# A change to a kernel

A Trainium2 kernel in raw Bass. Each change is traced through the code before it is run; then its result is given, and at the end why.

## The inputs

From the reference program:

~~~python
kernel_name = 'mk_decoder_preln_d2_seqx_r4_218c71'
~~~

The reference program's inputs, by name, type and shape:

~~~text
x: float32 [16, 256, 256]
ctx_1024: float32 [16, 256, 256]
fside_Bx1xSxS2_0: float32 [16, 1, 256, 256]
L0_attn_Wq: float32 [16, 256, 64]
L0_attn_Wk: float32 [16, 256, 64]
L0_attn_Wv: float32 [16, 256, 64]
L0_attn_Wo: float32 [16, 64, 256]
L0_attn_bq: float32 [16, 64]
L0_attn_bk: float32 [16, 64]
L0_attn_bv: float32 [16, 64]
L0_attn_bo: float32 [256]
L0_xattn_Wq: float32 [1024, 256]
L0_xattn_Wk: float32 [1024, 256]
L0_xattn_Wv: float32 [1024, 256]
L0_xattn_Wo: float32 [256, 1024]
L0_ffn_norm_weight: float32 [256]
L0_ffn_gate_w: float32 [8, 256]
L0_ffn_w1: float32 [8, 512, 256]
L0_ffn_b1: float32 [8, 512]
L0_ffn_w2: float32 [8, 256, 512]
L0_ffn_b2: float32 [8, 256]
L1_attn_w_qkv: float32 [768, 256]
L1_attn_w_out: float32 [256, 256]
L1_xattn_Wq: float32 [256, 256]
L1_xattn_bq: float32 [256]
L1_xattn_Wk: float32 [256, 256]
L1_xattn_bk: float32 [256]
L1_xattn_Wv: float32 [256, 256]
L1_xattn_bv: float32 [256]
L1_ffn_w_q: float32 [256, 512]
L1_ffn_w_k: float32 [256, 512]
L1_ffn_w_gate: float32 [256, 64]
L1_ffn_value_experts: float32 [8, 8, 256, 64]
L1_ffn_output_experts: float32 [8, 8, 64, 256]
~~~

## The kernel

This version passes the check below. Parts that the changes do not touch are left out, as marked.

~~~python
from contextlib import ExitStack
import concourse.bass as bass
from concourse import mybir
ALU = mybir.AluOpType
ACT = mybir.ActivationFunctionType
F32 = mybir.dt.float32
F32R = mybir.dt.float32r
U32 = mybir.dt.uint32
X = mybir.AxisListType.X
P = 128
D = 256
DC = D // P
S = 256
ST = S // P
# ... lines 15 to 20 stand in the diff
def late(g, n):
    return not isinstance(g, int) or g >= n
# ... lines 23 to 38 left out
    at = back % steps
# ... lines 40 to 47 left out
class Pieces:
    STAGES = 2
    def __init__(self, nc, ctx, tag, stage, list):
        self.stage, self.list = stage, list
        self.moved = [ctx.enter_context(nc.semaphore(f"{tag}_moved{n}")) for n in range(self.STAGES)]
        self.rounded = ctx.enter_context(nc.semaphore(f"{tag}_rounded"))
        self.split = ctx.enter_context(nc.semaphore(f"{tag}_split"))
    def load(self, eng, first, last):
        for n in range(first, min(last, len(self.list))):
            src = self.list[n][2]
            if n >= self.STAGES:
                eng.wait_ge(self.split, n - self.STAGES + 1)
            eng.dma_start(self.stage[:, n % self.STAGES, 0:src.shape[1]], src).then_inc(self.moved[n % self.STAGES], 16)
    def load_rest(self, eng):
        self.load(eng, self.STAGES, len(self.list))
        eng.wait_ge(self.split, len(self.list))
    def round(self, nc, act, first, last):
        for n in range(first, min(last, len(self.list))):
            high, _, src = self.list[n]
            act.wait_ge(self.moved[n % self.STAGES], 16 * (n // self.STAGES + 1))
            nc.scalar.copy(high, self.stage[:, n % self.STAGES, 0:src.shape[1]]).then_inc(self.rounded, 1)
    def rest(self, nc, dve, first, last):
        for n in range(first, min(last, len(self.list))):
            high, low, src = self.list[n]
            dve.wait_ge(self.rounded, n + 1)
            nc.vector.tensor_tensor(low, self.stage[:, n % self.STAGES, 0:src.shape[1]], high.bitcast(F32),
                                    ALU.subtract).then_inc(self.split, 1)
def product3(nc, out, stationary, moving, start, stop, **kw):
    (sh, sl), (mh, ml) = stationary, moving
# ... lines 77 to 86 stand in the diff
            nc.gpsimd.memset(c.ident[:], 0.0).then_inc(filled, 1)
            nc.gpsimd.memset(c.causal[:], 0.0).then_inc(filled, 1)
            nc.gpsimd.memset(c.causal_min[:], 0.0).then_inc(filled, 1)
            nc.gpsimd.memset(c.half[:], 64 ** -0.5).then_inc(filled, 1)
            nc.gpsimd.memset(c.head16[:], 0.25).then_inc(filled, 1)
            nc.gpsimd.memset(c.head16k[:], 1.0).then_inc(filled, 1)
            pool.wait_ge(filled, 6)
            nc.gpsimd.affine_select(out=c.ident[:], in_=c.ident[:], compare_op=ALU.not_equal, fill=1.0,
                                    base=0, pattern=[[-1, P]], channel_multiplier=1).then_inc(const_ready, 1)
            for mask, fill in ((c.causal, NEG_L0), (c.causal_min, NEG_MIN)):
                nc.gpsimd.affine_select(out=mask[:, P:], in_=mask[:, P:], compare_op=ALU.is_ge, fill=fill,
                                        base=0, pattern=[[-1, P]], channel_multiplier=1).then_inc(const_ready, 1)
            ready = 3
            for mask, width in ((c.half, 64), (c.head16, 16), (c.head16k, 16)):
                n = P // width
                nc.gpsimd.affine_select(out=mask[:], in_=mask[:], compare_op=ALU.is_ge, fill=0.0, base=0,
                                        pattern=[[-width, n]], channel_multiplier=1).then_inc(const_ready, 1)
                ready += 1
                pool.wait_ge(const_ready, ready)
                nc.gpsimd.affine_select(out=mask[:], in_=mask[:], compare_op=ALU.is_ge, fill=0.0, base=width - 1,
                                        pattern=[[width, n]], channel_multiplier=-1).then_inc(const_ready, 1)
                ready += 1
        @block.sync
        def _(sp):
# ... lines 111 to 125 stand in the diff
                nc.vector.tensor_reduce(half[:], heads[:].rearrange("p (r t) -> p t r", t=2), X, ALU.add)
def batch_stats(nc, dve, c, stats, b, bn=None, mv2=None):
    bn = c.bn if bn is None else bn
    mv2 = c.mv2 if mv2 is None else mv2
    if late(b, 1):
        dve.wait_ge(stats, 3 * b)
    dve.sem_inc(c.waited, 1)
    for i in range(ST):
        last = nc.vector.bn_stats(bn[:, i, :], c.x[:, bass.ds(b * ST + i, 1), :].rearrange("p a d -> p (a d)"))
    last.then_inc(stats, 1)
    dve.wait_ge(stats, 3 * b + 1)
    dve.sem_inc(c.waited, 1)
    for i in range(ST):
        last = nc.vector.bn_aggr(mv2[:, i, :], bn[:, i, :])
    last.then_inc(stats, 1)
    dve.wait_ge(stats, 3 * b + 2)
    nc.vector.tensor_scalar(c.mv[:, bass.ds(b * ST, ST), :].rearrange("p a d -> p (a d)"),
                            mv2[:].rearrange("p a d -> p (a d)"), 1.0, None, ALU.mult).then_inc(stats, 1)
# ... lines 144 to 150 stand in the diff
        def sem(name):
            c.spent.append(ctx.enter_context(nc.semaphore(f"{tag}_{name}")))
            return c.spent[-1]
# ... lines 154 to 159 stand in the diff
            mask_stage = sb("mask_stage", [P, ST, S])
            mask = sb("mask", [P, ST, S])
        if cross:
# ... lines 163 to 178 left out
        rstd_s = sem("rstd")
        xn_ready = sem("xn_ready")
# ... lines 181 to 206 left out
        stats = sem("stats")
        block = ctx.enter_context(nc.Block())
# ... lines 209 to 211 left out
        def _(sp):
            def context(b):
                if late(b, 1):
                    sp.wait_ge(ctx_ready, b)
                    sp.wait_ge(mask_ready, b)
                sp.dma_start(ctx_stage[:], c.dram["ctxT"][:, bass.ds(b, 1), :, :].rearrange("p a c s -> p (a c) s")).then_inc(ctx_in, 16)
                sp.dma_start(mask_stage[:], c.dram["mask"][:, bass.ds(b, 1), :, :].rearrange("p a c s -> p (a c) s")).then_inc(mask_in, 16)
            if cross:
                context(0)
            pieces.load_rest(sp)
            load_next(sp)
            if cross:
                with sp.Fori(1, B) as b:
                    context(b)
        @block.tensor
        def _(pe):
            part = lambda s, n: [t[:, s, n * D:(n + 1) * D] for t in w]
            def turn_x(b):
                pe.wait_ge(xn_ready, b + 1)
                if late(b, 1):
                    pe.wait_ge(q_ready, PAIRS * b)
# ... lines 233 to 237 left out
            def project(g, s, b):
                if s == 0:
                    pe.wait_ge(xnT_ready, b + 1)
# ... lines 241 to 247 stand in the diff
                last.then_inc(proj, 1)
                if s == 0 and cross:
                    pe.wait_ge(ctx_ready, b + 1)
                src = ctxT if cross else xnT
                if late(g, 1):
                    pe.wait_ge(v_ready, g)
                    if cross:
                        pe.wait_ge(k_ready, g)
# ... lines 256 to 261 stand in the diff
                last.then_inc(proj, 1)
# ... lines 263 to 309 left out
            def slot(b, s):
# ... lines 311 to 318 left out
                if at := lagged(b, s, 4, PAIRS):
                    values(at[0], at[1])
                if at := lagged(b, s, 5, PAIRS):
                    output(*at)
            turn_x(0)
            steps(pe, slot)
# ... lines 325 to 332 stand in the diff
                for i in range(ST):
                    n = b * ST + i
                    last = nc.vector.tensor_scalar(xn[:, i, :], c.x[:, bass.ds(n, 1), :].rearrange("p a d -> p (a d)"),
                                                   c.mv[:, bass.ds(n, 1), 0:1].rearrange("p a d -> p (a d)"),
                                                   rstd[:, bass.ds(n, 1)], ALU.subtract, ALU.mult)
                last.then_inc(xn_ready, 1)
# ... lines 339 to 360 left out
            def row_max(g, s, j):
# ... lines 362 to 365 left out
                for i in range(ST):
                    n = (i + 1) * P if causal else S
                    add = c.causal[:, (ST - 1 - i) * P:(ST - 1 - i) * P + n] if causal else mask[:, i, :]
# ... lines 369 to 371 left out
            def invert(g, s):
                dve.wait_ge(exped, 2 * g + 2)
                r = 2 * (s % 4)
                nc.vector.reciprocal(inv[:, r:r + 2, :], sums[:, r:r + 2, :]).then_inc(inverted, 1)
# ... lines 376 to 383 left out
            def rest_z(g, s):
# ... lines 385 to 387 left out
                if bias is not None:
                    nc.vector.scalar_tensor_tensor(zT[1][:, s % 2, :], z, bias["v"][:, s:s + 1], high,
                                                   ALU.add, ALU.subtract).then_inc(zT_ready, 1)
                else:
                    nc.vector.tensor_tensor(zT[1][:, s % 2, :], z, high, ALU.subtract).then_inc(zT_ready, 1)
            def rest_inputs(b):
# ... lines 394 to 403 stand in the diff
                nc.vector.tensor_tensor(xb, xb, ps_out[:], ALU.add).then_inc(out_read, 1)
            def add_bias(b):
                dve.wait_ge(out_read, b + 1)
                for i in range(ST):
                    xt = c.x[:, bass.ds(b * ST + i, 1), :].rearrange("p a d -> p (a d)")
                    last = nc.vector.tensor_tensor(xt, xt, bo[:], ALU.add)
                last.then_inc(biased, 1)
            def new_stats(b):
                if bo is not None:
# ... lines 413 to 415 left out
                batch_stats(nc, dve, c, stats, b)
            def slot(b, s):
# ... lines 418 to 425 stand in the diff
                if s == PAIRS - 1 and (not isinstance(b, int) or b + 1 < B):
                    rest_inputs(b + 1)
                if at := lagged(b, s, 1, PAIRS):
                    if at[1] == 0 and cross:
# ... lines 430 to 435 left out
                if s == 2 and (not isinstance(b, int) or b + 1 < B):
# ... lines 437 to 440 left out
                if late(b, 1) and s == 5 and bo is not None:
# ... lines 442 to 460 stand in the diff
                if cross:
                    act.wait_ge(ctx_in, 16 * b + 16)
                    if late(b, 1):
                        act.wait_ge(proj, 2 * PAIRS * b)
# ... lines 465 to 470 left out
            def take_kv(g, s):
# ... lines 472 to 476 left out
                else:
                    nc.scalar.activation(kT[:, s % 2, :], ps_kv[:, 0:S], ACT.Identity,
                                         bias=bias["k"][:, s:s + 1]).then_inc(k_ready, 1)
                if late(g, PAIRS):
                    act.wait_ge(z_done, g + 2 - s % 2 - PAIRS)
                nc.scalar.copy(v[:, s - s % 2:s - s % 2 + 2, s % 2, :],
                               ps_kv[:, S:2 * S].rearrange("p (n m) -> p n m", n=2)).then_inc(v_ready, 1)
            def take_z(g, s):
# ... lines 485 to 488 left out
                if bias is not None:
                    nc.scalar.activation(zT[0][:, s % 2, :], z, ACT.Identity, bias=bias["v"][:, s:s + 1]).then_inc(zT_round, 1)
# ... lines 491 to 511 left out
                    nc.scalar.copy(prT[:, r, :, :].rearrange("p t s -> p (t s)"), ps_t[j][:]).then_inc(prT_ready, 1)
            def slot(b, s):
# ... lines 514 to 521 stand in the diff
                if s == PAIRS - 1 and (not isinstance(b, int) or b + 1 < B):
                    take_xT(b + 1)
                if at := lagged(b, s, 3, PAIRS):
                    take_prT(at[0], at[1], 0)
                    take_prT(at[0], at[1], 1)
# ... lines 527 to 534 stand in the diff
    NT = -(-(TOPS * TILES + E - 1) // 4) * 4
    WORDS, PER = NT // 4, 4
    Q = TOPS * TILES
    RT, RR, RY = 4, 4, 3
    with ExitStack() as ctx:
        sb = lambda name, shape, dt=F32, room=ctx: room.enter_context(nc.sbuf_tensor(f"{tag}_{name}", shape, dt))
        ps = lambda name: ctx.enter_context(nc.psum_tensor(f"{tag}_{name}", [P, 512], F32))
        sem = lambda name: c.kept.enter_context(nc.semaphore(f"{tag}_{name}"))
        rstd = sb("rstd", [P, TILES])
# ... lines 544 to 547 left out
        wt, slot_at = c.wt, c.slot_at
# ... lines 549 to 565 left out
        zeros = run[0][:, 0:Q // 2, :].rearrange("p n e -> p (n e)")
# ... lines 567 to 590 left out
        root = sem("root")
        zeroed = sem("zeroed")
        cleared = sem("cleared")
# ... lines 594 to 600 left out
        made = sem("made")
# ... lines 602 to 621 left out
        xt = lambda n: c.x[:, n:n + 1, :].rearrange("p a d -> p (a d)")
        mean = lambda n: c.mv[:, n:n + 1, 0:1].rearrange("p a d -> p (a d)")
        flat = lambda ap: ap.rearrange("p a b -> p (a b)")
        def all_stored(eng):
            for k in range(RY):
                eng.wait_ge(y_out[k], 16 * len(range(k, NT, RY)))
        def owners(eng):
            eng.wait_ge(made, CHOICES)
# ... lines 630 to 633 left out
        block = ctx.enter_context(nc.Block())
        @block.sync
        def _(sp):
            pieces.load_rest(sp)
            load_next(sp)
            for k in range(RT):
                sp.wait_ge(scattered[k], 16 * TOPS * (TILES // RT))
            sp.wait_ge(cleared, 16)
            def load_rows(n):
                if n >= RR:
                    sp.wait_ge(xT_ps, n - RR + 1)
                sp.dma_start(rows[:, n % RR, :], c.slots[n]).then_inc(rows_in[n % RR], 16)
            def store_y(n):
                sp.wait_ge(y_ready, n + 1)
                sp.dma_start(c.y[n], y[:, n % RY, :]).then_inc(y_out[n % RY], 16)
            for n in range(NT + 8):
                if n < NT:
                    load_rows(n)
                if n >= 8:
                    store_y(n - 8)
            all_stored(sp)
        @block.gpsimd
# ... lines 656 to 664 stand in the diff
                           allow_small_or_imprecise_dtypes=True).then_inc(made_pool, 1)
            nc.gpsimd.iota(tile_no[:], pattern=[[1, NT], [0, E - 1]], base=0, channel_multiplier=0,
                           allow_small_or_imprecise_dtypes=True).then_inc(made_pool, 1)
            for k in range(PER):
                nc.gpsimd.memset(power[:, :, k:k + 1], float(16 ** k)).then_inc(made_pool, 1)
            nc.gpsimd.memset(run[1][:, 0:Q // 2, :], 0.0).then_inc(made_pool, 1)
            for n in range(2):
                nc.gpsimd.memset(ends[n][:, 0:4], 0.0).then_inc(made_pool, 1)
            nc.gpsimd.memset(ones_f, 1.0).then_inc(made_pool, 1)
# ... lines 674 to 679 stand in the diff
            pool.wait_ge(made, CHOICES)
            for n in range(TILES):
                pool.wait_ge(again, n + 1)
                for r in range(TOPS):
                    pool.indirect_dma_start(c.slots.rearrange("n p d -> (n p) d"),
                                            bass.IndirectOffsetOnAxis(ap=slot_at[:, r, n:n + 1], axis=0),
                                            t[:, n % RT, :], None).then_inc(scattered[n % RT], 16)
            for n in range(NT):
                pool.wait_ge(gelu_done, n + 1)
                if n >= 2:
                    pool.wait_ge(y_ps, n - 1)
                nc.gpsimd.tensor_copy(hT[0][:, n % 2], h[:, n % 2]).then_inc(h_round, 1)
        @block.tensor
        def _(pe):
# ... lines 694 to 703 left out
            def gates(b):
                pe.wait_ge(tT_ready, b + 1)
                if b == 0:
                    pe.wait_ge(pieces.split, 1)
# ... lines 708 to 965 left out
def small_heads(nc, c, tag, w_qk, w_v, load_next, softmax, bq=None, bk=None, bv=None, w_out=None):
    TOPS = 2
# ... lines 968 to 974 left out
    with ExitStack() as ctx:
        sb = lambda name, shape: ctx.enter_context(nc.sbuf_tensor(f"{tag}_{name}", shape, F32))
        ps = lambda name: ctx.enter_context(nc.psum_tensor(f"{tag}_{name}", [P, 512], F32))
        def sem(name):
            s = ctx.enter_context(nc.semaphore(f"{tag}_{name}"))
            if not softmax:
                c.spent_l1.append(s)
            return s
        rstd = sb("rstd", [P, TILES])
# ... lines 984 to 987 left out
        split = sb("split", [P, 2, S])
# ... lines 989 to 999 left out
        else:
            low = sb("low", [P, 2 * S])
            keep = sb("keep", [P, 3 * P])
            o_all = sb("o_all", [P, ST, D])
            oT = sb("oT", [P, DC, S])
            fetched = sb("fetched", [P, ST, TOPS, D])
# ... lines 1006 to 1011 stand in the diff
        ps_t = [ps("ps_t0"), ps("ps_t1")]
        ps_back = ps_z[:, S:2 * S] if softmax else ps_t[1][:, 0:S]
        root = sem("root")
        if not softmax:
            gathered = [sem(f"gathered{i}") for i in range(ST)]
            weighted = sem("weighted")
            half_sum = sem("half_sum")
            summed = sem("summed")
# ... lines 1020 to 1022 left out
        xn_ready = sem("xn_ready")
# ... lines 1024 to 1034 left out
        keep_made = sem("keep_made")
# ... lines 1036 to 1051 left out
        stats = sem("stats")
        block = ctx.enter_context(nc.Block())
        @block.sync
        def _(sp):
            if not softmax:
                load_next(sp)
            else:
                def batch(b):
                    if late(b, 1):
                        sp.wait_ge(ctx_ready, b)
                    sp.dma_start(ctx_stage[:], c.dram["ctxT"][:, bass.ds(b, 1), :, :].rearrange("p a c s -> p (a c) s")).then_inc(ctx_in, 16)
                def store_x(b):
                    sp.wait_ge(added, STEPS * b + STEPS)
                    sp.dma_start(c.mid[bass.ds(b, 1)].rearrange("b p i d -> p (b i) d"),
                                 c.x[:, bass.ds(b * ST, ST), :]).then_inc(c.mid_out, 16)
                batch(0)
                load_next(sp)
                batch(1)
                with sp.Fori(2, B) as b:
                    batch(b)
                    store_x(b - 2)
                store_x(B - 2)
                store_x(B - 1)
                sp.wait_ge(c.mid_out, 16 * B)
# ... lines 1076 to 1087 stand in the diff
                            pool.wait_ge(summed, ST * (b - 1) + i + 1)
                        for r in range(TOPS):
                            pool.indirect_dma_start(fetched[:, i, r, :], None, c.y.rearrange("n p d -> (n p) d"),
                                                    bass.IndirectOffsetOnAxis(ap=c.slot_at[:, r, b * ST + i:b * ST + i + 1], axis=0)
                                                    ).then_inc(gathered[i], 16)
                def add_experts(b):
                    for i in range(ST):
                        n = b * ST + i
                        xt = c.x[:, n, :]
                        pool.wait_ge(gathered[i], 16 * TOPS * (b + 1))
# ... lines 1098 to 1109 stand in the diff
            @block.gpsimd
            def _(pool):
# ... lines 1112 to 1119 left out
                def apart(g, s, b):
# ... lines 1121 to 1124 left out
                    nc.gpsimd.tensor_scalar(split[:, s % 2, :], qk[:, s // 2, 0, :], c.half16[:, s % 2:s % 2 + 1], None,
                                            ALU.mult).then_inc(split_ready, 1)
# ... lines 1127 to 1274 left out
        def _(dve):
# ... lines 1276 to 1278 left out
            if softmax:
                dve.wait_ge(root, 1)
# ... lines 1281 to 1289 stand in the diff
            def invert(b):
                at = rstd[:, bass.ds(b * ST, ST)]
                dve.wait_ge(rooted, b + 1)
                nc.vector.reciprocal(at, at).then_inc(inverted, 1)
            def normalise(b):
# ... lines 1295 to 1303 left out
                last.then_inc(xn_ready, 1)
            def features(g, s, b):
# ... lines 1306 to 1309 left out
                nc.vector.scalar_tensor_tensor(qk[:, s // 2].rearrange("p w s -> p (w s)"), ps_p[:], 0.0, low[:],
                                               ALU.max, ALU.add).then_inc(qk_ready, 1)
# ... lines 1312 to 1359 left out
            def add_output(b):
                dve.wait_ge(out_ps, b + 1)
                xb = c.x[:, bass.ds(b * ST, ST), :].rearrange("p a d -> p (a d)")
                nc.vector.tensor_tensor(xb, xb, ps_t[0][:], ALU.add).then_inc(added, 1)
            def new_stats(b):
                dve.wait_ge(added, STEPS * b + STEPS if softmax else b + 1)
                batch_stats(nc, dve, c, stats, b)
            def slot(b, s):
# ... lines 1368 to 1399 left out
                if s == 1 and (not isinstance(b, int) or b + 1 < B):
                    if not softmax:
# ... lines 1402 to 1410 stand in the diff
                new_stats(B - 1)
        @block.scalar
        def _(act):
            if softmax:
                nc.scalar.activation(rstd[:], c.mv[:, :, 1:2].rearrange("p a d -> p (a d)"), ACT.Sqrt,
                                     bias=c.eps[:]).then_inc(root, 1)
            c.wait_weights(act, tag)
            def take_root(b):
                act.wait_ge(stats_in, 3 * b + 3)
                nc.scalar.activation(rstd[:, bass.ds(b * ST, ST)],
                                     c.mv[:, bass.ds(b * ST, ST), 1:2].rearrange("p a d -> p (a d)"), ACT.Sqrt,
                                     bias=c.eps[:]).then_inc(rooted, 1)
# ... lines 1423 to 1426 left out
            def take_qk(g, s, b):
# ... lines 1428 to 1430 left out
                if softmax:
# ... lines 1432 to 1434 left out
                    for w, bias in enumerate((bq, bk)):
                        last = nc.scalar.activation(qk[:, s // 2, w, :], ps_p[:, w * S:(w + 1) * S], ACT.Identity,
                                                    bias=bias[:, s // 2:s // 2 + 1])
# ... lines 1438 to 1445 left out
            def apart(g, s, b):
# ... lines 1447 to 1449 left out
                nc.scalar.mul(split[:, s % 2, :], qk[:, s // 2, 1, :], c.half16k[:, s % 2:s % 2 + 1]).then_inc(split_ready, 1)
# ... lines 1451 to 1472 left out
            def slot(b, s):
# ... lines 1474 to 1494 left out
                if not softmax and s == 0 and (not isinstance(b, int) or b + 1 < B):
                    take_root(b + 1)
                if w_out is not None and (at := lagged(b, s, B_LAG + 1, STEPS)) and at[1] == STEPS - 1:
                    act.wait_ge(oT_ps, at[2] + 1)
                    if late(at[2], 1):
# ... lines 1500 to 1512 stand in the diff
        sb = lambda name, shape, dt=F32: ctx.enter_context(nc.sbuf_tensor(f"{tag}_{name}", shape, dt))
        ps = lambda name: ctx.enter_context(nc.psum_tensor(f"{tag}_{name}", [P, 512], F32))
        sem = lambda name: ctx.enter_context(nc.semaphore(f"{tag}_{name}"))
        qk_round = sem("qk_round")
        qk_split = sem("qk_split")
        rstd = sb("rstd", [P, TILES])
# ... lines 1519 to 1548 left out
        root = sem("root")
        xn_ready = sem("xn_ready")
# ... lines 1551 to 1554 left out
        gate_ps = sem("gate_ps")
        gate_exp = sem("gate_exp")
# ... lines 1557 to 1562 stand in the diff
        proj = sem("proj")
        q_ready = sem("q_ready")
# ... lines 1565 to 1580 left out
        x_in = sem("x_in")
# ... lines 1582 to 1585 left out
        MADE = 8
        sel = pr[:].rearrange("p r n -> p (r n)")[:, 0:E * P].rearrange("p (e j m) -> p e j m", e=E, j=2)
        block = ctx.enter_context(nc.Block())
        @block.sync
        def _(sp):
            mid = lambda b: c.mid[bass.ds(b, 1)].rearrange("b p i d -> p (b i) d")
            def load_xn(b):
                if late(b, 1):
                    sp.wait_ge(xnT_ps, b)
                sp.dma_start(xn[:], mid(b)).then_inc(x_in, 16)
            def load_sum(b):
                if late(b, 1):
                    sp.wait_ge(stored, 16 * b)
                sp.dma_start(x_sum[:], mid(b)).then_inc(sum_in, 16)
            def store(b):
                sp.wait_ge(added, b + 1)
# ... lines 1602 to 1611 stand in the diff
                load_xn(b + 1)
                store(b - 2)
                load_sum(b - 1)
            for b in range(B - 3, B - 1):
                store(b)
                load_sum(b + 1)
            store(B - 1)
# ... lines 1619 to 1626 stand in the diff
            nc.gpsimd.affine_select(out=sel, in_=sel, compare_op=ALU.not_equal, fill=1.0, base=0,
                                    pattern=[[-1, E], [-E, 2], [0, 64]], channel_multiplier=1).then_inc(made, 1)
            for s in range(STEPS):
                nc.gpsimd.tensor_copy(oneT[:, s, :], one[:].rearrange("p i s n -> p (i s n)")).then_inc(made, 1)
            pool.wait_ge(made, 3)
# ... lines 1632 to 1638 stand in the diff
                    pe.wait_ge(q_ready, STEPS * b)
                    pe.wait_ge(maxed, 2 * STEPS * b - 2)
# ... lines 1641 to 1721 left out
                last.then_inc(one_ps, 1)
            def spread_one(g, s, k, b, batches):
# ... lines 1724 to 1729 stand in the diff
                    last = nc.tensor.matmul(ps_g[:, n * S:(n + 1) * S], spread[:, 2 * k + n].rearrange("p j m -> p (j m)"),
                                            oneT[:, s, :], start=True, stop=True)
                last.then_inc(spread_ps, 1)
            def output(g, s, k, b):
# ... lines 1734 to 1736 left out
                if not late(b, 1) and k % 2 == 0:
                    pe.wait_ge(pieces.split, HEADS + 2 * s + k // 2 + 1)
# ... lines 1739 to 1745 left out
            def slot(b, s):
# ... lines 1747 to 1768 left out
                    output(four[0], four[1], K - 1, four[2])
# ... lines 1770 to 1783 stand in the diff
                    n = b * ST + i
                    last = nc.vector.tensor_scalar(xn[:, i, :], xn[:, i, :],
                                                   c.mv[:, bass.ds(n, 1), 0:1].rearrange("p a d -> p (a d)"),
                                                   rstd[:, bass.ds(n, 1)], ALU.subtract, ALU.mult)
                last.then_inc(xn_ready, 1)
# ... lines 1789 to 1874 left out
            def add_to_x(b):
# ... lines 1876 to 1878 left out
                nc.vector.tensor_tensor(xb, xb, ps_out[:], ALU.add).then_inc(added, 1)
            def slot(b, s):
# ... lines 1881 to 1908 left out
                if not late(b, 2):
                    n = 2 * (STEPS * b + s) + AHEAD
                    pieces.rest(nc, dve, n, n + 2)
                if not late(b, WHOLE) and b == WHOLE - 1 and s >= 2:
                    for n in range(2 * s - 4, 2 * s - 2):
                        dve.wait_ge(qk_round, n + 1)
# ... lines 1915 to 1926 stand in the diff
                act.wait_ge(xnT_ps, b + 1)
# ... lines 1928 to 1969 left out
            def slot(b, s):
# ... lines 1971 to 1986 left out
                if not late(b, 2):
                    n = 2 * (STEPS * b + s) + AHEAD
                    pieces.round(nc, act, n, n + 2)
                if not late(b, WHOLE) and b == WHOLE - 1 and s >= 2:
                    act.wait_ge(pieces.split, len(pieces.list))
# ... lines 1992 to 2000 stand in the diff
    def pairs_hda(*ws):
# ... lines 2002 to 2037 left out
def program(nc, dram, mid, slots, y, out):
    c = Core()
    c.mid = mid
    c.slots = slots
# ... lines 2042 to 2046 left out
    with ExitStack() as ctx:
        c.kept = ctx
        sb = lambda name, shape: ctx.enter_context(nc.sbuf_tensor(name, shape, F32))
        sem = lambda name: ctx.enter_context(nc.semaphore(name))
        c.mv = sb("mean_var", [P, TILES, 2])
        c.bn = sb("bn", [P, ST, 6])
        c.mv2 = sb("mv2", [P, ST, 2])
        c.begun = sem("begun")
        c.mid_out = sem("mid_out")
        c.waited = sem("waited")
        c.pool_waited = sem("pool_waited")
        c.eps = sb("eps", [P, 1])
# ... lines 2059 to 2065 left out
        c.wt = sb("expert_weight", [P, 2, TILES])
        c.slot_at = ctx.enter_context(nc.sbuf_tensor("slot_at", [P, 2, TILES], U32))
        c.x_in = [sem(f"x_in{q}") for q in range(X_PARTS)]
        loads = {}
        def load(eng, tag, dst, src):
            eng.dma_start(dst, src).then_inc(loads[tag][0], 16)
            loads[tag][1] += 16
# ... lines 2073 to 2075 left out
        def weights(ctx, tag, **shapes):
            w = {k: ctx.enter_context(nc.sbuf_tensor(f"{tag}_weights_{k}", [P, *shape], F32)) for k, shape in shapes.items()}
            def fetch(eng):
                for k in w:
                    src = dram[f"{tag}_{k}"]
                    if len(src.shape) == 1:
                        src = src.partition_broadcast(P)
                    load(eng, tag, w[k][:], src)
# ... lines 2084 to 2086 left out
        def halves(ctx, name, shape):
            return [ctx.enter_context(nc.sbuf_tensor(f"{name}_{n}", [P, *shape], F32R)) for n in ("rounded", "rest")]
# ... lines 2089 to 2095 left out
        pieces = {tag: Pieces(nc, ctx, tag, stage, []) for tag in ("a0", "c0", "f0", "f1")}
# ... lines 2097 to 2099 left out
        pieces["c0"].list += [(None, None, dram["c0_w"][:, n]) for n in range(Pieces.STAGES)]
        def load_c0(sp):
            pieces["c0"].load(sp, 0, Pieces.STAGES)
        with ExitStack() as room:
            c.causal = room.enter_context(nc.sbuf_tensor("causal", [P, 2 * P], F32))
# ... lines 2105 to 2116 stand in the diff
        flat = lambda ap: ap.rearrange("p a b m -> p (a b m)") if len(ap.shape) == 4 else ap.rearrange("p a m -> p (a m)")
# ... lines 2118 to 2180 left out
    slots = nc.dram_tensor("f0_slot_rows", (72, P, D), F32, kind="Internal").ap()
# ... lines 2182 to 2185 left out
~~~

## The check

Each version is built for the chip and then run in the instruction-level simulator with its race detector on. The run must end, and the outputs must be finite and agree with the reference within bounds. A version can fail by a data race, a semaphore race, a deadlock, NaN or inf, wrong values, a read of memory that it has not written, or a refusal by the build. The simulator fills memory that was never written with NaN and refuses most reads of bytes that still belong to an earlier tile.

## Change 1, to the kernel above

~~~diff
--- before.py
+++ after.py
@@ -15,6 +15,7 @@
 B = 16
 TILES = B * ST
 X_PARTS = 8
+MEASURED = TILES // X_PARTS
 LN_EPS = 1e-5
 NEG_L0 = -100000.0
 NEG_MIN = -1.0e30
@@ -77,10 +78,10 @@
     nc.tensor.matmul(out, sh, mh, start=start, stop=False, **kw)
     nc.tensor.matmul(out, sh, ml, start=False, stop=False, **kw)
     return nc.tensor.matmul(out, sl, mh, start=False, stop=stop, **kw)
-def constants(nc, c):
+def constants(nc, c, load_first):
     with nc.semaphore("s_zero") as filled, nc.semaphore("s_const") as const_ready, \
-            nc.semaphore("s_stats") as stats, nc.sbuf_tensor("bn_all", [P, TILES, 6], F32) as bn_all, \
-            nc.Block() as block:
+            nc.semaphore("s_stats") as stats, nc.sbuf_tensor("bn_first", [P, MEASURED, 6], F32) as bn_all, \
+            nc.sbuf_tensor("spare_first", [P, 1], F32) as spare, nc.Block() as block:
         c.spent += [filled, const_ready, stats]
         @block.gpsimd
         def _(pool):
@@ -111,15 +112,20 @@
             for q in range(X_PARTS):
                 t = TILES // X_PARTS
                 sp.dma_start(c.x[:, q * t:(q + 1) * t, :], c.dram["x"][:, q * t:(q + 1) * t, :]).then_inc(c.x_in[q], 16)
+        @block.scalar
+        def _(act):
+            load_first(act)
+            act.wait_ge(c.begun, 1)
+            nc.scalar.activation(spare[:], c.eps[:], ACT.Sqrt)
         @block.vector
         def _(dve):
             nc.vector.memset(c.eps[:], LN_EPS).then_inc(c.begun, 1)
-            for n in range(TILES):
+            for n in range(MEASURED):
                 if n % (TILES // X_PARTS) == 0:
                     dve.wait_ge(c.x_in[n // (TILES // X_PARTS)], 16)
                 nc.vector.bn_stats(bn_all[:, n, :], c.x[:, n, :]).then_inc(stats, 1)
-            dve.wait_ge(stats, TILES)
-            for n in range(TILES):
+            dve.wait_ge(stats, MEASURED)
+            for n in range(MEASURED):
                 nc.vector.bn_aggr(c.mv[:, n, :], bn_all[:, n, :])
             dve.wait_ge(const_ready, 9)
             for half, heads in ((c.half16, c.head16), (c.half16k, c.head16k)):
@@ -144,7 +150,9 @@
 def attention(nc, c, tag, pieces, w, load_next, cross=False, causal=False, bias=None, bo=None):
     PAIRS = 8
     LAST = 5
-    AHEAD = 3
+    AHEAD = 2
+    known = TILES if cross else MEASURED
+    PARTS = {0: (1, 2), 1: (3, 4), 2: (5,), 3: (6,), 4: (7,)}
     with ExitStack() as ctx:
         sb = lambda name, shape, dt=F32: ctx.enter_context(nc.sbuf_tensor(f"{tag}_{name}", shape, dt))
         ps = lambda name: ctx.enter_context(nc.psum_tensor(f"{tag}_{name}", [P, 512], F32))
@@ -154,6 +162,9 @@
         rstd = sb("rstd", [P, TILES])
         xn = sb("xn", [P, ST, D])
         xnT = [sb(f"xnT{n}", [P, DC, S], F32R) for n in range(2)]
+        if not cross:
+            bn_rest = sb("bn_rest", [P, TILES - MEASURED, 6])
+            measured = sem("measured")
         if cross:
             ctx_stage = sb("ctx_stage", [P, DC, S])
             ctxT = [sb(f"ctxT{n}", [P, DC, S], F32R) for n in range(2)]
@@ -241,7 +252,7 @@
                 if late(g, 1):
                     pe.wait_ge(q_ready, g)
                 if not late(b, 1):
-                    pe.wait_ge(pieces.split, s + 2 - s % 2)
+                    pe.wait_ge(pieces.split, s + 1)
                 cols = lambda n, dc: [t[:, dc * P:(dc + 1) * P] for t in part(s, n)]
                 for dc in range(DC):
                     last = product3(nc, ps_q[:, 0:S], cols(0, dc), [t[:, dc, :] for t in xnT], dc == 0, dc == DC - 1)
@@ -256,6 +267,8 @@
                 for dc in range(DC):
                     product3(nc, ps_kv[:, 0:S], cols(1, dc), [t[:, dc, :] for t in src], dc == 0, dc == DC - 1)
                 i = s % 2
+                if not late(b, 1):
+                    pe.wait_ge(pieces.split, s + 2 - s % 2)
                 for dc in range(DC):
                     last = product3(nc, ps_kv[:, S:2 * S], [t[:, dc, i * P:(i + 1) * P] for t in src],
                                     part(s - i + dc, 2), dc == 0, dc == DC - 1)
@@ -325,8 +338,24 @@
         @block.vector
         def _(dve):
             dve.wait_ge(rstd_s, 1)
-            nc.vector.reciprocal(rstd[:], rstd[:]).then_inc(rstd_s, 1)
+            nc.vector.reciprocal(rstd[:, 0:known], rstd[:, 0:known]).then_inc(rstd_s, 1)
             dve.wait_ge(rstd_s, 2)
+            def measure(s):
+                tiles = lambda at: [n for q in PARTS.get(at, ()) for n in range(MEASURED * q, MEASURED * (q + 1))]
+                for q in PARTS.get(s, ()):
+                    dve.wait_ge(c.x_in[q], 16)
+                for n in tiles(s):
+                    nc.vector.bn_stats(bn_rest[:, n - MEASURED, :], c.x[:, n, :]).then_inc(measured, 1)
+                if tiles(s - 1):
+                    dve.wait_ge(measured, tiles(s - 1)[-1] + 1 - MEASURED)
+                    for n in tiles(s - 1):
+                        last = nc.vector.bn_aggr(c.mv[:, n, :], bn_rest[:, n - MEASURED, :])
+                    if not tiles(s):
+                        last.then_inc(measured, 1)
+            def invert_rest():
+                dve.wait_ge(rstd_s, 3)
+                nc.vector.reciprocal(rstd[:, known:], rstd[:, known:]).then_inc(rstd_s, 1)
+                dve.wait_ge(rstd_s, 4)
             def normalise(b):
                 if late(b, 1):
                     dve.wait_ge(xnT_ps, b)
@@ -394,10 +423,14 @@
                 flat = lambda t: t[:].rearrange("p c s -> p (c s)")
                 dve.wait_ge(xnT_round, b + 1)
                 nc.vector.tensor_tensor(flat(xnT[1]), ps_q[:], flat(xnT[0]).bitcast(F32), ALU.subtract).then_inc(xnT_ready, 1)
+                if isinstance(b, int) and b == 0 and not cross:
+                    pieces.rest(nc, dve, 1, AHEAD)
                 if cross:
                     dve.wait_ge(ctx_round, b + 1)
                     nc.vector.tensor_tensor(flat(ctxT[1]), flat(ctx_stage), flat(ctxT[0]).bitcast(F32),
                                             ALU.subtract).then_inc(ctx_ready, 1)
+                    if isinstance(b, int) and b == 0:
+                        pieces.rest(nc, dve, 1, AHEAD)
             def add_to_x(b):
                 dve.wait_ge(projected, PAIRS * b + PAIRS)
                 xb = c.x[:, bass.ds(b * ST, ST), :].rearrange("p a d -> p (a d)")
@@ -418,8 +451,6 @@
                 if at := lagged(b, s, 5, PAIRS):
                     rest_z(at[0], at[1])
                 if at := lagged(b, s, 0, PAIRS):
-                    if not late(b, 1):
-                        pieces.rest(nc, dve, s + AHEAD, s + AHEAD + 1)
                     take_q(at[0], at[1])
                     if cross:
                         rest_k(at[0], at[1])
@@ -442,19 +473,30 @@
                     add_bias(after)
                 if late(b, 1) and s == (5 if bo is None else 6):
                     new_stats(after)
+                if not late(b, 1):
+                    if not cross:
+                        measure(s)
+                    pieces.rest(nc, dve, s + AHEAD, s + AHEAD + 1)
+                if not cross and not late(b, 1) and s == PAIRS - 1:
+                    invert_rest()
             normalise(0)
+            pieces.rest(nc, dve, 0, 1)
             rest_inputs(0)
-            pieces.rest(nc, dve, 0, AHEAD)
+            if bias is not None:
+                c.wait_weights(dve, tag)
             steps(dve, slot)
             if bo is not None:
                 add_bias(B - 1)
             new_stats(B - 1)
         @block.scalar
         def _(act):
-            nc.scalar.activation(rstd[:], c.mv[:, :, 1:2].rearrange("p a d -> p (a d)"), ACT.Sqrt,
+            nc.scalar.activation(rstd[:, 0:known], c.mv[:, 0:known, 1:2].rearrange("p a d -> p (a d)"), ACT.Sqrt,
                                  bias=c.eps[:]).then_inc(rstd_s, 1)
-            if bias is not None:
-                c.wait_weights(act, tag)
+            def take_rest():
+                act.wait_ge(measured, TILES - MEASURED + 1)
+                act.wait_ge(rstd_s, 2)
+                nc.scalar.activation(rstd[:, known:], c.mv[:, known:, 1:2].rearrange("p a d -> p (a d)"), ACT.Sqrt,
+                                     bias=c.eps[:]).then_inc(rstd_s, 1)
             def take_xT(b):
                 act.wait_ge(xnT_ps, b + 1)
                 nc.scalar.copy(xnT[0][:].rearrange("p c s -> p (c s)"), ps_q[:]).then_inc(xnT_round, 1)
@@ -514,8 +556,6 @@
                 if at := lagged(b, s, 5, PAIRS):
                     take_z(at[0], at[1])
                 if at := lagged(b, s, 0, PAIRS):
-                    if not late(b, 1):
-                        pieces.round(nc, act, s + AHEAD, s + AHEAD + 1)
                     if cross:
                         round_q(at[0], at[1])
                     take_kv(at[0], at[1])
@@ -527,8 +567,14 @@
                 if at := lagged(b, s, 1, PAIRS):
                     exponentials(at[0], at[1], 0)
                     exponentials(at[0], at[1], 1)
+                if not late(b, 1):
+                    pieces.round(nc, act, s + AHEAD, s + AHEAD + 1)
+                if not cross and not late(b, 1) and s == PAIRS - 2:
+                    take_rest()
+            pieces.round(nc, act, 0, AHEAD)
             take_xT(0)
-            pieces.round(nc, act, 0, AHEAD)
+            if bias is not None:
+                c.wait_weights(act, tag)
             steps(act, slot)
 def routed_experts(nc, c, tag, pieces, w1, w2, gate_w, b1, b2, norm_w, load_next):
     E, HID, FC, TOPS = 8, 512, 4, 2
@@ -656,9 +702,6 @@
         def _(pool):
             nc.gpsimd.memset(rms_eps[:], 1e-6).then_inc(root, 1)
             nc.gpsimd.memset(zeros, 0.0).then_inc(zeroed, 1)
-            pool.wait_ge(zeroed, 1)
-            pool.dma_start(c.slots.rearrange("n p d -> p n d"),
-                           zeros.unsqueeze(1).broadcast_to([P, NT, D])).then_inc(cleared, 16)
             nc.gpsimd.iota(rev[:], pattern=[[0, TILES], [-1, E]], base=E, channel_multiplier=0,
                            allow_small_or_imprecise_dtypes=True).then_inc(made_pool, 1)
             nc.gpsimd.iota(step128[:], pattern=[[P, TILES]], base=0, channel_multiplier=0,
@@ -674,6 +717,9 @@
             pool.wait_ge(made_pool, 11)
             nc.gpsimd.affine_select(out=tri_f, in_=ones_f, compare_op=ALU.is_gt, fill=0.0, base=0,
                                     pattern=[[1, P]], channel_multiplier=-1).then_inc(made_pool, 1)
+            pool.wait_ge(zeroed, 1)
+            pool.dma_start(c.slots.rearrange("n p d -> p n d"),
+                           zeros.unsqueeze(1).broadcast_to([P, NT, D])).then_inc(cleared, 16)
             for spent in c.spent:
                 pool.sem_clear(spent)
             pool.wait_ge(cleared, 16)
@@ -1006,6 +1052,7 @@
             bn_in = sb("bn_in", [P, ST, 6])
             mv_in = sb("mv_in", [P, ST, 2])
             spare = sb("spare", [P, 1])
+            early = sb("early", [P, 1])
         ps_p = ps("ps_p")
         ps_s = [ps(f"ps_s{j}") for j in range(J)]
         ps_z = ps("ps_z")
@@ -1076,12 +1123,13 @@
         if not softmax:
             @block.gpsimd
             def _(pool):
-                nc.gpsimd.memset(keep[:], 1.0).then_inc(keep_made, 1)
-                pool.wait_ge(keep_made, 1)
-                for blk in (0, 2):
-                    nc.gpsimd.affine_select(out=keep[:, blk * P:(blk + 1) * P], in_=keep[:, blk * P:(blk + 1) * P],
-                                            compare_op=ALU.is_ge, fill=0.0, base=0, pattern=[[1, P]],
-                                            channel_multiplier=-1).then_inc(keep_made, 1)
+                def make_keep():
+                    nc.gpsimd.memset(keep[:], 1.0).then_inc(keep_made, 1)
+                    pool.wait_ge(keep_made, 1)
+                    for blk in (0, 2):
+                        nc.gpsimd.affine_select(out=keep[:, blk * P:(blk + 1) * P], in_=keep[:, blk * P:(blk + 1) * P],
+                                                compare_op=ALU.is_ge, fill=0.0, base=0, pattern=[[1, P]],
+                                                channel_multiplier=-1).then_inc(keep_made, 1)
                 def fetch(b):
                     for i in range(ST):
                         if b:
@@ -1098,12 +1146,14 @@
                         for r in range(TOPS):
                             nc.gpsimd.tensor_scalar(fetched[:, i, r, :], fetched[:, i, r, :], c.wt[:, r, n:n + 1], None,
                                                     ALU.mult).then_inc(weighted, 1)
-                        pool.wait_ge(weighted, TOPS * n + 1)
+                        pool.wait_ge(weighted, TOPS * (n - ST) + 1)
                         nc.gpsimd.tensor_tensor(xt, xt, fetched[:, i, 0, :], ALU.add).then_inc(half_sum, 1)
-                        pool.wait_ge(weighted, TOPS * n + 2)
+                        pool.wait_ge(weighted, TOPS * (n - ST) + 2)
                         pool.wait_ge(half_sum, n + 1)
                         nc.gpsimd.tensor_tensor(xt, xt, fetched[:, i, 1, :], ALU.add).then_inc(summed, 1)
-                for b in range(B):
+                fetch(0)
+                make_keep()
+                for b in range(1, B):
                     fetch(b)
                     add_experts(b)
         else:
@@ -1281,9 +1331,16 @@
                 nc.vector.reciprocal(rstd[:], rstd[:]).then_inc(root, 1)
                 dve.wait_ge(root, 2)
             dve.wait_ge(filled, 2)
-            if not softmax:
-                dve.wait_ge(keep_made, 3)
             c.wait_weights(dve, tag)
+            def add_first():
+                for i in range(ST):
+                    xt = c.x[:, i, :]
+                    dve.wait_ge(gathered[i], 16 * TOPS)
+                    nc.vector.scalar_tensor_tensor(xt, fetched[:, i, 0, :], c.wt[:, 0, i:i + 1], xt, ALU.mult,
+                                                   ALU.add).then_inc(half_sum, 1)
+                    dve.wait_ge(half_sum, i + 1)
+                    nc.vector.scalar_tensor_tensor(xt, fetched[:, i, 1, :], c.wt[:, 1, i:i + 1], xt, ALU.mult,
+                                                   ALU.add).then_inc(summed, 1)
             def measure(b):
                 dve.wait_ge(summed, ST * b + ST)
                 batch_stats(nc, dve, c, stats_in, b, bn_in, mv_in)
@@ -1402,9 +1459,12 @@
                         invert(b + 1)
                     normalise(b + 1)
             if not softmax:
+                add_first()
                 measure(0)
                 invert(0)
             normalise(0)
+            if not softmax:
+                dve.wait_ge(keep_made, 3)
             run_steps(dve, STEPS, slot, LAST)
             if w_out is not None:
                 add_output(B - 1)
@@ -1500,13 +1560,14 @@
                         act.wait_ge(out_ps, at[2])
                     nc.scalar.copy(oT[:].rearrange("p c s -> p (c s)"), ps_t[0][:]).then_inc(oT_ready, 1)
             if not softmax:
+                nc.scalar.activation(early[:], c.eps[:], ACT.Sqrt)
                 take_root(0)
             take_xT(0)
             run_steps(act, STEPS, slot, LAST)
 def gated_heads(nc, c, tag, pieces, w_qk, qk_halves, w_gate, w_val, w_out, load_own):
     STEPS, E, HEADS, LAST, OUT_LAG = 4, 8, 8, 5, 4
     K = 4
-    AHEAD = 3
+    AHEAD = 2
     WHOLE = 2
     qk_rounded, qk_rest = qk_halves
     with ExitStack() as ctx:
@@ -1557,6 +1618,7 @@
         pick_s = sem("pick_s")
         top_kept = sem("top_kept")
         made = sem("made")
+        revved = sem("revved")
         chosen = sem("chosen")
         one_ps = sem("one_ps")
         oneT_ready = sem("oneT_ready")
@@ -1602,10 +1664,10 @@
                 sp.dma_start(c.out[:, bass.ds(b * ST, ST), :], x_sum[:]).then_inc(stored, 16)
             load_xn(0)
             load_own(sp)
+            pieces.load(sp, Pieces.STAGES, 6)
             load_sum(0)
-            pieces.load(sp, Pieces.STAGES, 7)
             load_xn(1)
-            pieces.load(sp, 7, 12)
+            pieces.load(sp, 6, 12)
             load_xn(2)
             pieces.load(sp, 12, len(pieces.list))
             with sp.Fori(2, B - 1) as b:
@@ -1619,8 +1681,9 @@
             sp.wait_ge(stored, 16 * B)
         @block.gpsimd
         def _(pool):
+            pool.wait_ge(xn_ready, 1)
             nc.gpsimd.iota(rev[:], pattern=[[0, ST * HEADS], [-1, E]], base=E, channel_multiplier=0,
-                           allow_small_or_imprecise_dtypes=True).then_inc(root, 1)
+                           allow_small_or_imprecise_dtypes=True).then_inc(revved, 1)
             nc.gpsimd.memset(one[:], 0.0).then_inc(made, 1)
             nc.gpsimd.memset(sel, 0.0).then_inc(made, 1)
             pool.wait_ge(made, 2)
@@ -1632,7 +1695,6 @@
             nc.gpsimd.tensor_copy(spread[:], sel).then_inc(made, 1)
         @block.tensor
         def _(pe):
-            c.wait_weights(pe, tag)
             def turn_x(b):
                 pe.wait_ge(xn_ready, b + 1)
                 if late(b, 1):
@@ -1724,6 +1786,7 @@
                 if late(g, 1) or k:
                     pe.wait_ge(zgT_ready, K * g + k)
                 if s == 0 and k == 0:
+                    pe.wait_ge(made, MADE)
                     pe.wait_ge(oneT_ready, b + 1)
                     pe.wait_ge(gate_exp, batches)
                 for n in range(2):
@@ -1770,14 +1833,13 @@
                 if now and s == STEPS - 1:
                     turn_one(b)
             turn_x(0)
-            pe.wait_ge(made, MADE)
+            c.wait_weights(pe, tag)
             run_steps(pe, STEPS, slot, LAST)
         @block.vector
         def _(dve):
-            dve.wait_ge(made, MADE)
+            dve.wait_ge(root, 1)
+            nc.vector.reciprocal(rstd[:], rstd[:]).then_inc(root, 1)
             dve.wait_ge(root, 2)
-            nc.vector.reciprocal(rstd[:], rstd[:]).then_inc(root, 1)
-            dve.wait_ge(root, 3)
             def normalise(b):
                 dve.wait_ge(x_in, 16 * b + 16)
                 for i in range(ST):
@@ -1915,12 +1977,14 @@
                         nc.vector.tensor_tensor(qk_rest[:, n], w_qk[:, n], qk_rounded[:, n].bitcast(F32),
                                                 ALU.subtract).then_inc(qk_split, 1)
             normalise(0)
+            pieces.rest(nc, dve, 0, 1)
             rest_x(0)
-            pieces.rest(nc, dve, 0, AHEAD)
+            pieces.rest(nc, dve, 1, AHEAD)
+            dve.wait_ge(made, MADE)
+            dve.wait_ge(revved, 1)
             run_steps(dve, STEPS, slot, LAST)
         @block.scalar
         def _(act):
-            act.wait_ge(root, 1)
             nc.scalar.activation(rstd[:], c.mv[:, :, 1:2].rearrange("p a d -> p (a d)"), ACT.Sqrt,
                                  bias=c.eps[:]).then_inc(root, 1)
             def take_xT(b):
@@ -1992,9 +2056,9 @@
                     for n in range(2 * s - 4, 2 * s - 2):
                         act.wait_ge(proj, STEPS * b + n + 1)
                         nc.scalar.copy(qk_rounded[:, n], w_qk[:, n]).then_inc(qk_round, 1)
+            pieces.round(nc, act, 0, AHEAD)
             take_xT(0)
             act.wait_ge(made, MADE)
-            pieces.round(nc, act, 0, AHEAD)
             run_steps(act, STEPS, slot, LAST)
 def layouts(v):
     import numpy as np
@@ -2105,12 +2169,10 @@
             w = halves(room, "a0_w", [8, 4 * D])
             attention_pieces("a0", w)
             a0, load_a0 = weights(room, "a0", bq=[8], bk=[8], bv=[8], bo=[D])
-            with nc.Block() as block:
-                @block.scalar
-                def _(act):
-                    pieces["a0"].load(act, 0, Pieces.STAGES)
-                    load_a0(act)
-            constants(nc, c)
+            def load_first(act):
+                pieces["a0"].load(act, 0, Pieces.STAGES)
+                load_a0(act)
+            constants(nc, c, load_first)
             attention(nc, c, "a0", pieces["a0"], w, load_c0, causal=True,
                       bias={"q": a0["bq"], "k": a0["bk"], "v": a0["bv"]}, bo=a0["bo"])
         pieces["c0"].list.clear()
~~~

### Trace

**Step 1, the diff in order.**
- `MEASURED` = 32 // 8 = 4.
- `constants` takes `load_first`. `bn_all` shrinks to 4 tiles, `spare_first` appears, ScalarE issues the loads and one Sqrt, and VectorE measures only part 0 of x.
- `attention`: `AHEAD` 3 to 2, `known`, `PARTS`, `bn_rest`, semaphore `measured`. The split waits, pieces rounds/rests and `wait_weights` move; `measure`, `take_rest` and `invert_rest` are new.
- `routed_experts`: the clearing DMA moves behind the pool setup.
- `small_heads`: batch 0 is added on VectorE (`add_first`), `make_keep` follows `fetch(0)`, the `weighted` counts shift, and `early` gets a Sqrt.
- `gated_heads`: `AHEAD` 2, `revved`, `root` recounted, pool waits `xn_ready`, `made` waits move, SP load order changes.
- `program`: the loads go through `load_first`.

**Step 2, constants.** Is `c.eps` read before it is written? `act.wait_ge(c.begun, 1)` follows the increment on the `memset(c.eps[:])`, so no. `spare` has no later reader. VectorE loops n=0..3, waits `x_in[0]` at n=0, then `stats` 4, and aggregates rows 0..3. Parts 1..7 may still be in flight when the block ends. They are read next by `measure`, which has its own `x_in[q]` waits.

**Step 3, measure, by hand at b=0.**
- s=0: parts 1,2, tiles 4..11, `measured` reaches 8; `tiles(-1)` is empty.
- s=1: tiles 12..19, reaching 16; the wait is 11+1-4 = 8, then rows 4..11 are aggregated.
- s=2: tiles 20..23, reaching 20; wait 16.
- s=3: tiles 24..27, reaching 24; wait 20.
- s=4: tiles 28..31, reaching 28; wait 24.
- s=5: no tiles; wait 28, aggregate rows 28..31, and `last.then_inc` gives 29.

`take_rest` waits 32-4+1 = 29, which agrees. The unsignalled aggregates are earlier on VectorE, whose queue the Trainium skill (PSUM page) describes as strict FIFO, and the final increment comes behind them.

**Step 4, rstd.** Can anything read columns 4..31 too early? ScalarE's first Sqrt gives `rstd_s` 1 and VectorE's reciprocal gives 2. `take_rest` at s=6 waits 2 and gives 3. `invert_rest` at s=7 waits 3, gives 4 and waits 4. `normalise(1)` at b=0, s=2 uses columns 2,3, inside `known`. `normalise(2)` at b=1 comes after the wait for 4. `new_stats(0)` at b=1 writes mv rows 0,1 only, so it does not meet the Sqrt over `known:`. For cross, `known` is 32 and neither helper is called, so the missing `measured` is never looked up. `add_to_x` for later batches follows VectorE's waits on all parts of x.

**Step 5, attention pieces.** Before the slots, pieces 0,1 are rounded and split, giving 2. Slot s adds piece s+2. The PE at s=0 waits 1, then 2 for v, both from the preamble. At s=2 it waits 3 then 4, and piece 3 comes from slot 1. At s=6 it waits 7 then 8, and piece 7 comes from slot 5. At s=7 the need is 8. The v product reads parts s-i and s-i+1, exactly what `s + 2 - s % 2` covers.

Could the new place at the slot end form a cycle? Vector slot 0's `rest(2)` waits `rounded` 3 from ScalarE slot 0, which waits moved[0] 32; SP issues that load at split 1. No wait there needs a later PE slot. In the preamble ScalarE rounds both before `take_xT(0)`, VectorE rests piece 0 after normalise, and piece 1 inside `rest_inputs(0)` in both branches, once each. In cross, SP reaches `context(1)` after split 8 at slot 5, ahead of its use at s=7.

**Step 6, bias.** Moving `c.wait_weights(act, tag)` behind `take_xT(0)` might expose a bias read. `take_xT` has no bias, and both ScalarE and VectorE wait before `steps`. VectorE uses q, v and bo only from there on. This closes.

**Step 7, clearing DMA.** `zeros` is a view of `run[0]`. Does a pool write now come between? The skipped instructions write rev, step128, tile_no, power, `run[1]`, ends and ones_f. In the old order these were already unordered against the DMA's read, and `zeroed` is still waited directly before the DMA. `made_pool` still runs 11, then 12. VectorE's first write of `run[0]` stands in left-out lines. `cleared` is still waited by pool and SP ahead of the scatters and row loads.

**Step 8, small_heads counts.** `fetch(0)` issues two gathers per i, so `gathered[i]` = 32. VectorE waits 32, raises `half_sum` to i+1, waits it, then raises `summed`. Pool's `fetch(1)` waits `summed` 1 and 2 before overwriting `fetched[:, 0]` and `[:, 1]`, so both vector reads are done. At n=2, `weighted` waits are 2*0+1 and 2, starting from zero; at n=3 they are 3 and 4; the last, n=31, 59 and 60. `half_sum` at n=2 waits 3: two from VectorE, ordered before by `summed`, and one from pool. At n=31 it waits 32.

Can two engines' increments meet one wait? Pool cannot raise either semaphore before `summed` ≥ 2, so VectorE's waits on `half_sum` 1,2 and `measure(0)`'s wait on 2 see only VectorE. The scalar_tensor_tensor operands are SBUF with a [P,1] `c.wt`, all starting at partition 0. `keep_made` reaches 1+2 = 3, waited before `run_steps`. Pool makes keep before `fetch(1)` blocks, and VectorE's `add_first` does not need it, so there is no cycle.

**Step 9, gated_heads start.** The root sequence is now: ScalarE 1, VectorE waits 1, gives 2, waits 2. Pool waits `xn_ready` 1, and `normalise(0)` needs only rstd and x_in. VectorE's `rest_x(0)` needs ScalarE's `take_xT(0)`, which needs `turn_x(0)` on the PE; none waits `made` first. `made` sums 2+1+4+1 = 8. VectorE and ScalarE wait it before their slots, so `one`, `pr` and `oneT` are not overwritten earlier. PE's reads of spread and oneT come behind `pe.wait_ge(made, MADE)` at s=0, k=0. `rev` is covered by `revved`.

**Step 10, gated pieces.** Split is 2 before the slots and 2t+4 after slot t. The output for step s is in slot s+4 and needs at most 8+2s+2 = 2s+10; slot s+3 gives 2(s+3)+4 = 2s+10, just enough. At (1,2), t=6, pieces 14,15 complete 16 before ScalarE's wait for the whole list can pass, and ScalarE has already rounded them. SP: piece 5 needs split 4, reached in slot (0,0), then xn(1) is issued; the old piece 6 needed 5, reached in the same slot. Piece 11 needs 10, in slot (0,3), then xn(2). The value products' wait is left out; two heads per step would need 2s+2, which slot s-1 provides.

**Step 11, weighing.** No suspicion reached a failure. Space growth is under 1 KiB, and the total cannot be formed. The riskiest new access is VectorE's `add_first` on `fetched` beside pool's next gathers; it is closed by `pool.wait_ge(summed, ST * (b - 1) + i + 1)`. Remaining doubt lies in the left-out waits on `pieces.split` and the writer of `run[0]`. The forecast is that the version will pass.

Verdict before the run: it passes the check (chance of passing: 78 in 100).

### Result

The version passed the check. It also gave the right result on a Trainium2 chip.

## Why change 1 passed

A near version failed with a data race:

~~~text
RaceCondition: Single-core race (core 0)
READ(a0_weights_bq) without proper synchronization with prior op WRITE(a0_weights_bq) that updates w_a0 to 16, but this READ only waited on w_a0 >= 0. The prior op is SDMA packets on HWDGE queue of Activation (qActDynamicHW) engines 0,1,2,3,4,5,6,7,8,9,10,11,12,13,14,15 (#2 on engine 0).
Prior Instruction I-91 : ACT DMACopy out=[dt.float32@a0_weights_bq_set:[[8, 128], [1, 8]]] in=[dt.float32@in_a0_bq_set:[[8, 128], [1, 8]]] queue=qActDynamicHW mode=Copy oob_is_err=True cce_op=AluOpType.bypass single_packet=False ant_dge_precooked=True  update:S[w_a0]+=16
[cut]
~~~

From that version to this one:

~~~diff
--- before.py
+++ after.py
@@ -483,4 +483,6 @@
             pieces.rest(nc, dve, 0, 1)
             rest_inputs(0)
+            if bias is not None:
+                c.wait_weights(dve, tag)
             steps(dve, slot)
             if bo is not None:
@@ -1051,4 +1053,5 @@
             mv_in = sb("mv_in", [P, ST, 2])
             spare = sb("spare", [P, 1])
+            early = sb("early", [P, 1])
         ps_p = ps("ps_p")
         ps_s = [ps(f"ps_s{j}") for j in range(J)]
@@ -1558,5 +1561,5 @@
                     nc.scalar.copy(oT[:].rearrange("p c s -> p (c s)"), ps_t[0][:]).then_inc(oT_ready, 1)
             if not softmax:
-                nc.scalar.activation(spare[:], c.eps[:], ACT.Sqrt)
+                nc.scalar.activation(early[:], c.eps[:], ACT.Sqrt)
                 take_root(0)
             take_xT(0)
~~~

The weak point is the move of `c.wait_weights(act, tag)` behind `take_xT(0)`. In the kernel before the change ScalarE waited for the bias loads first. VectorE's `dve.wait_ge(xnT_round, b + 1)` in `rest_inputs(0)` therefore implied that they had landed, and later bias reads on VectorE were covered without a wait of their own.

After the move, `xnT_round` proves nothing about `bq`. What keeps VectorE right is the new pair `if bias is not None:` / `c.wait_weights(dve, tag)` directly before `steps(dve, slot)`.

The near version lacks that pair. Its message names the DMA `I-91` writing `a0_weights_bq`, which updates `w_a0` to 16, and a read that "only waited on w_a0 >= 0". The reading instruction is cut; it is likely VectorE's query step, `take_q`, whose body is left out.

The deciding rule is on the DMA page of the Trainium skill: data has landed only when the full completion count has arrived. The message shows the checker applying it. By that page the unordered read could take stale bytes on a chip as well; the near version on a chip is not run.

The trace in hindsight. The forecast was right. Step 6 decided it: both engines wait before `steps`. It did not name the old cover through `xnT_round`, and step 11 ranked `add_first` as riskier.

Step 7 is false in "The skipped instructions write rev, step128, tile_no, power, `run[1]`, ends and ones_f": the DMA also moved behind the `affine_select` that writes `tri_f`. The other recounted numbers hold, among them 29 for `measured`, 59 and 60 for `weighted`, 8 for `made`.

Step 4's place for `normalise(1)`, step 6's list of bias readers, and step 10's value wait rested on left-out lines. The pass settles, for the checker, the doubts over `pieces.split` and `run[0]`.

To carry over. When a wait for a DMA moves later on one engine, list the other engines that were covered only through that engine's later increments, and check that each now waits, before its first read, for the DMA itself or for an increment that comes behind the moved wait.
